# A change to a kernel

A Trainium2 kernel in raw Bass. Each change is traced through the code before it is run; then its result is given, and at the end why.

## The inputs

From the reference program:

~~~python
kernel_name = 'mk_dlrm_tower_d1_rec_r8_3f83d3'
~~~

The reference program's inputs, by name, type and shape:

~~~text
dense_ctx: float32 [1024, 16]
ids: int32 [1024, 32]
tbl_0: float32 [12500, 64]
tbl_1: float32 [125000, 64]
tbl_2: float32 [125000, 64]
tbl_3: float32 [1250, 64]
tbl_4: float32 [1250, 64]
tbl_5: float32 [125000, 64]
tbl_6: float32 [1000, 64]
tbl_7: float32 [1250, 64]
tbl_8: float32 [12500, 64]
tbl_9: float32 [12500, 64]
tbl_10: float32 [12500, 64]
tbl_11: float32 [1000, 64]
tbl_12: float32 [1250, 64]
tbl_13: float32 [1250, 64]
tbl_14: float32 [1250, 64]
tbl_15: float32 [12500, 64]
tbl_16: float32 [1000, 64]
tbl_17: float32 [1000, 64]
tbl_18: float32 [1250, 64]
tbl_19: float32 [1000, 64]
tbl_20: float32 [1000, 64]
tbl_21: float32 [1000, 64]
tbl_22: float32 [1000, 64]
tbl_23: float32 [1250, 64]
tbl_24: float32 [12500, 64]
tbl_25: float32 [1250, 64]
tbl_26: float32 [1250, 64]
tbl_27: float32 [12500, 64]
tbl_28: float32 [1250, 64]
tbl_29: float32 [1250, 64]
tbl_30: float32 [1000, 64]
tbl_31: float32 [1000, 64]
W_top1: float32 [208, 512]
b_top1: float32 [512]
W_top2: float32 [512, 256]
b_top2: float32 [256]
W_top3: float32 [256, 1]
L0_rec_W1: float32 [128, 1024]
L0_rec_b1: float32 [128]
L0_rec_W2: float32 [128, 2048]
L0_rec_b2: float32 [128]
~~~

## The kernel

This version passes the check below.

~~~python
from contextlib import ExitStack
import concourse.bass as bass
from concourse import mybir
F32 = mybir.dt.float32
F32R = mybir.dt.float32r
BF16 = mybir.dt.bfloat16
I32 = mybir.dt.int32
U32 = mybir.dt.uint32
ALU = mybir.AluOpType
ACT = mybir.ActivationFunctionType
AX_X = mybir.AxisListType.X
P = 128
FIELDS = 32
D = 64
NB = 1024
TILES = NB // P
DD = 4
N = DD * P
PER_TILE = D // DD
CHUNKS = TILES * PER_TILE
HID = 64
CIN = 128
DENSE = 16
TOP1, TOP2 = 512, 256
PARTS = 3
YS, XS = 4, 4
BETA = (31, 30, 16, 13)
B16 = 2
SPLIT = XS - 1
E_WHOLE = 3
WHOLE_RING = 10
RAW_RING = 10
PART_RING = 10
WHOLE = (YS - 1) + YS + E_WHOLE
L1_AT = YS - 1
PARTS_AFTER = 7
Y_FROM = (2, 3, 4)
L1_AFTER = (3, 3, 4, 4)
PAIRS = (YS - 1) * SPLIT + 1
GATHER_IN = PER_TILE - 3
EMB_TILES = 2
MT1, MT2 = TOP1 // P, TOP2 // P
HALF = 512
def whole_before(c):
    return c * WHOLE + YS
def dlrm_tower(nc, dense, ids, tables, W_top1, b_top1, W_top2, b_top2, W_top3,
               W1a, W1b, b1, W2, b2, identity, select, out):
    with ExitStack() as ctx:
        def sb(name, shape, dt=F32):
            return ctx.enter_context(nc.sbuf_tensor(name, shape, dt))
        def sem(name):
            return ctx.enter_context(nc.semaphore(name))
        idx = sb("idx", [P, TILES, FIELDS], I32)
        idxs = sb("idxs", [P, FIELDS], I32)
        land = sb("land", [P, FIELDS, D])
        emb = sb("emb", [P, FIELDS, EMB_TILES * D])
        ident = sb("ident", [P, P])
        sel = sb("sel", [PARTS * FIELDS, YS + 1, P], BF16)
        identb = sb("identb", [P, P], BF16)
        w1t = sb("w1t", [P, YS + 1, CIN])
        w2t = sb("w2t", [P, YS * XS, CIN])
        w16h = sb("w16h", [P, CIN], F32R)
        w16l = sb("w16l", [P, CIN], F32R)
        bias1 = sb("bias1", [P, 1])
        bias2 = sb("bias2", [P, 1])
        parts = sb("parts", [P, DD, PARTS, FIELDS], BF16)
        rest = sb("rest", [P, DD, FIELDS])
        stack = sb("stack", [PARTS * FIELDS, 2, N], BF16)
        bsb = sb("bsb", [P, 2, N])
        w2h = sb("w2h", [P, PAIRS, CIN], F32R)
        w2l = sb("w2l", [P, PAIRS, CIN], F32R)
        whole = sb("whole", [P, WHOLE_RING, N])
        raw = sb("raw", [P, RAW_RING, N])
        high = sb("high", [P, PART_RING, N], F32R)
        low = sb("low", [P, PART_RING, N], F32R)
        xr = sb("xr", [P, 2, XS, N])
        raw16 = sb("raw16", [FIELDS, N])
        p16 = sb("p16", [P, N], F32R)
        d1 = sb("d1", [P, N])
        d2 = sb("d2", [P, N])
        z1 = sb("z1", [P, TILES * N])
        z2 = sb("z2", [P, TILES * N])
        za = sb("za", [P, NB])
        zb = xr[:, 0, 0:NB // N, :].rearrange("p r n -> p (r n)")
        zo = raw[:, 0:NB // N, :].rearrange("p r n -> p (r n)")
        wt1 = sb("wt1", [P, 2, TOP1])
        wt2 = sb("wt2", [P, MT1, TOP2])
        wt3 = sb("wt3", [P, MT2])
        bt1 = sb("bt1", [P, MT1])
        bt2 = sb("bt2", [P, MT2])
        ysb = land[0:1, :, :].rearrange("p f d -> p (f d)")[:, 0:NB]
        h1, h2 = whole[:, 0:MT1, :], whole[:, MT1:MT1 + MT2, :]
        w1s = whole[:, WHOLE_RING - 3, :].rearrange("p (j o) -> p j o", o=CIN)
        sel32 = whole[0:PARTS * FIELDS, WHOLE_RING - 2:, :].rearrange("p r n -> p (r n)")[:, 0:(YS + 1) * P]\
            .rearrange("p (j n) -> p j n", n=P)
        ybank = ctx.enter_context(nc.psum_tensor("ybank", [P, YS + 1, N], F32))
        misc = ctx.enter_context(nc.psum_tensor("misc", [P, N], F32))
        acc2 = ctx.enter_context(nc.psum_tensor("acc2", [P, 2, N], F32))
        misc_b = misc[:, :].bitcast(BF16)
        def ytile(j, parity):
            return ybank[:, YS if j == 0 and parity else j, :]
        s_idx = sem("s_idx")
        s_const = sem("s_const")
        s_w = sem("s_w")
        s_top = sem("s_top")
        s_gath = sem("s_gath")
        s_rows = sem("s_rows")
        s_idxs = sem("s_idxs")
        s_zero = sem("s_zero")
        s_cast = sem("s_cast")
        s_w1 = sem("s_w1")
        s_w2 = sem("s_w2")
        s_hi = sem("s_hi")
        s_rest = sem("s_rest")
        s_mid = sem("s_mid")
        s_parts = sem("s_parts")
        s_tp = sem("s_tp")
        s_stack = sem("s_stack")
        s_bgen = sem("s_bgen")
        s_b = sem("s_b")
        s_y = sem("s_y")
        s_whole = sem("s_whole")
        s_raw16 = sem("s_raw16")
        s_high16 = sem("s_high16")
        s_p16 = sem("s_p16")
        s_raw = sem("s_raw")
        s_high = sem("s_high")
        s_low = sem("s_low")
        s_wused = sem("s_wused")
        s_sum1 = sem("s_sum1")
        s_pused = sem("s_pused")
        s_x = sem("s_x")
        s_shuf = sem("s_shuf")
        s_d1 = sem("s_d1")
        s_d2 = sem("s_d2")
        s_z1 = sem("s_z1")
        s_z2 = sem("s_z2")
        s_sumd = sem("s_sumd")
        s_zf = sem("s_zf")
        s_mm = sem("s_mm")
        s_act = sem("s_act")
        s_out = sem("s_out")
        block = ctx.enter_context(nc.Block())
        @block.sync
        def _(sp):
            sp.dma_start(idx[:, :, :], ids.rearrange("(t p) f -> p t f", p=P)).then_inc(s_idx, 16)
            sp.dma_start(ident[:, :], identity).then_inc(s_const, 16)
            sp.dma_start(sel32[:, :, :], select.rearrange("p (j n) -> p j n", n=P)).then_inc(s_const, 16)
            sp.dma_start(w1t[:, :, :], W1a.rearrange("p (t o) -> p t o", o=CIN)).then_inc(s_w, 16)
            sp.dma_start(w1s[:, :, :], W1b.rearrange("p (t o) -> p t o", o=CIN)).then_inc(s_w, 16)
            sp.dma_start(w2t[:, :, :], W2.rearrange("p (t o) -> p t o", o=CIN)).then_inc(s_w, 16)
            sp.dma_start(bias1[:, :], b1).then_inc(s_w, 16)
            sp.dma_start(bias2[:, :], b2).then_inc(s_w, 16)
            sp.wait_ge(s_zero, 3)
            z_rows = HID + CIN
            sp.dma_start(wt1[HID:P, 0, :], W_top1[0:HID, :]).then_inc(s_top, 16)
            sp.dma_start(wt1[:, 1, :], W_top1[HID:z_rows, :]).then_inc(s_top, 16)
            sp.dma_start(wt1[0:DENSE, 0, :], W_top1[z_rows:z_rows + DENSE, :]).then_inc(s_top, 16)
            sp.dma_start(wt2[:, :, :], W_top2.rearrange("(k p) n -> p k n", p=P)).then_inc(s_top, 16)
            sp.dma_start(wt3[:, :], W_top3).then_inc(s_top, 16)
            sp.dma_start(bt1[:, :], b_top1).then_inc(s_top, 16)
            sp.dma_start(bt2[:, :], b_top2).then_inc(s_top, 16)
            sp.dma_start(za[0:DENSE, :], dense).then_inc(s_top, 16)
            for t in range(EMB_TILES):
                sp.wait_ge(s_gath, 16 * FIELDS * (t + 1))
                sp.dma_start(emb[:, :, t * D:(t + 1) * D], land[:, :, :]).then_inc(s_rows, 16)
            with sp.Fori(EMB_TILES, TILES) as t:
                sp.wait_ge(s_gath, t * (16 * FIELDS) + 16 * FIELDS)
                sp.wait_ge(s_parts, t * PER_TILE - PER_TILE)
                sp.dma_start(emb[:, :, bass.ds(t % EMB_TILES * D, D)], land[:, :, :]).then_inc(s_rows, 16)
            sp.wait_ge(s_act, 2 * (MT1 + MT2 + 1))
            sp.dma_start(out.rearrange("b o -> o b"), ysb[0:1, :]).then_inc(s_out, 16)
            sp.wait_ge(s_out, 16)
        @block.gpsimd
        def _(pool):
            def gather(f):
                nc.gpsimd.indirect_dma_start(
                    land[:, f, :], None, tables[f],
                    bass.IndirectOffsetOnAxis(idxs[:, f:f + 1].bitcast(U32), 0)).then_inc(s_gath, 16)
            def next_rows(t):
                nc.gpsimd.tensor_copy(idxs[:, :], idx[:, t, :] if isinstance(t, int) else
                                      idx[:, bass.ds(t, 1), :].rearrange("p t f -> p (t f)")).then_inc(s_idxs, 1)
            def low_parts(c, tiles):
                for i in tiles:
                    pool.wait_ge(s_high, c * PAIRS + i + 1)
                    if not (isinstance(c, int) and c == 0 and i < PART_RING):
                        pool.wait_ge(s_pused, c * PAIRS + (i + 1 - PART_RING))
                    nc.gpsimd.tensor_tensor(low[:, i % PART_RING, :], raw[:, i % RAW_RING, :],
                                            high[:, i % PART_RING, :].bitcast(F32), ALU.subtract)\
                      .then_inc(s_low, 1)
            def iteration(c, fields):
                low_parts(c, range(PAIRS))
                for f in fields:
                    gather(f)
            pool.wait_ge(s_idx, 16)
            next_rows(0)
            pool.wait_ge(s_idxs, 1)
            for f in range(FIELDS):
                gather(f)
            def share(g):
                return range(min(g, GATHER_IN) * FIELDS // GATHER_IN, min(g + 1, GATHER_IN) * FIELDS // GATHER_IN)
            pool.wait_ge(s_rows, 16)
            next_rows(1)
            pool.wait_ge(s_idxs, 2)
            for g in range(PER_TILE):
                iteration(g, share(g))
            with pool.Fori(1, TILES - 1) as t:
                pool.wait_ge(s_rows, t * 16 + 16)
                next_rows(t + 1)
                pool.wait_ge(s_idxs, t + 2)
                for g in range(PER_TILE):
                    iteration(t * PER_TILE + g, share(g))
            with pool.Fori(CHUNKS - PER_TILE, CHUNKS) as c:
                iteration(c, ())
        def transpose_parts(pe, c):
            pe.wait_ge(s_parts, c + 1)
            for dd in range(DD):
                last = nc.tensor.transpose(misc_b[0:PARTS * FIELDS, dd * P:(dd + 1) * P],
                                           parts[:, dd, :, :].rearrange("p k f -> p (k f)"), identb[:, :])
            last.then_inc(s_tp, 1)
        def make_y(j, parity):
            nc.tensor.matmul(ytile(j, parity), sel[:, j, :], stack[:, parity, :],
                             start=True, stop=True).then_inc(s_y, 1)
        def make_b(pe, c, parity):
            pe.wait_ge(s_stack, c + 1)
            nc.tensor.matmul(misc[:, :], sel[:, YS, :], stack[:, parity, :],
                             start=True, stop=True).then_inc(s_bgen, 1)
        def use_whole(pe, before, k, psum, weights, start, stop=False):
            pe.wait_ge(s_whole, before + k + 1)
            nc.tensor.matmul(psum, weights, whole[:, (k - L1_AT) % WHOLE_RING, :], start=start, stop=stop)\
              .then_inc(s_wused, 1)
        def use_p16(pe, c):
            pe.wait_ge(s_p16, c + 1)
            nc.tensor.matmul(misc[:, :], w16h[:, :], p16[:, :], start=False, stop=False)
            nc.tensor.matmul(misc[:, :], w16l[:, :], p16[:, :], start=False, stop=True).then_inc(s_sum1, 1)
        def use_split(pe, c, k, psum, last=False):
            slot = k % PART_RING
            pe.wait_ge(s_high, c * PAIRS + k + 1)
            nc.tensor.matmul(psum, w2h[:, k, :], high[:, slot, :], start=False, stop=False)
            nc.tensor.matmul(psum, w2l[:, k, :], high[:, slot, :], start=False, stop=False)
            pe.wait_ge(s_low, c * PAIRS + k + 1)
            nc.tensor.matmul(psum, w2h[:, k, :], low[:, slot, :], start=False, stop=last)\
              .then_inc(s_pused, 1)
        @block.tensor
        def _(pe):
            pe.wait_ge(s_const, 32)
            pe.wait_ge(s_w, 16 * 5)
            pe.wait_ge(s_w1, 2)
            pe.wait_ge(s_w2, 6)
            pe.wait_ge(s_cast, 2)
            transpose_parts(pe, 0)
            make_b(pe, 0, 0)
            for j in range(YS):
                make_y(j, 0)
            pe.wait_ge(s_b, 1)
            for j in range(YS):
                use_whole(pe, -L1_AT, L1_AT + j, misc[:, :], w1t[:, j, :], start=(j == 0))
            use_p16(pe, 0)
            def use_last(c, parity):
                use_split(pe, c, PAIRS - 1, acc2[:, parity, :], last=True)
            def next_parts(c):
                pe.wait_ge(s_x, 2 * c)
                pe.wait_ge(s_d1, c)
                transpose_parts(pe, c)
            next_parts(1)
            def iteration(c, parity, last=False, last2=False, first=False):
                at = whole_before(c)
                sum2 = acc2[:, parity, :]
                if not last:
                    make_b(pe, c + 1, 1 - parity)
                    make_y(0, 1 - parity)
                if not first:
                    use_last(c - 1, 1 - parity)
                for j in range(1, YS):
                    if j == 1 and not (isinstance(c, int) and c < 2):
                        pe.wait_ge(s_d2, c - 1)
                    use_whole(pe, at, j - 1, sum2, w2t[:, j * XS, :], start=(j == 1))
                for j in range(1, YS):
                    for a in range(1, XS):
                        k = (j - 1) * SPLIT + a - 1
                        if not last:
                            if k in Y_FROM:
                                turn = Y_FROM.index(k) + 1
                                pe.wait_ge(s_raw, c * PAIRS + turn * SPLIT)
                                make_y(turn, 1 - parity)
                        use_split(pe, c, k, sum2)
                        if not last and k in L1_AFTER:
                            for i in [i for i in range(YS) if L1_AFTER[i] == k]:
                                if i == 0:
                                    pe.wait_ge(s_b, c + 2)
                                use_whole(pe, at, L1_AT + i, misc[:, :], w1t[:, i, :], start=(i == 0))
                            if k == L1_AFTER[-1]:
                                use_p16(pe, c + 1)
                        if not (last or last2) and k == PARTS_AFTER:
                            next_parts(c + 2)
                for a in range(E_WHOLE):
                    use_whole(pe, at, L1_AT + (0 if last else YS) + a, sum2, w2t[:, a, :], start=False)
            iteration(0, 0, first=True)
            iteration(1, 1)
            with pe.Fori(2, CHUNKS - 3, 2) as c:
                iteration(c, 0)
                iteration(c + 1, 1)
            iteration(CHUNKS - 2, 0, last2=True)
            iteration(CHUNKS - 1, 1, last=True)
            use_last(CHUNKS - 1, 1)
            pe.wait_ge(s_top, 16 * 8)
            n = 0
            for half in range(NB // HALF):
                cols = slice(half * HALF, (half + 1) * HALF)
                pe.wait_ge(s_zf, 2 * (half + 1))
                for m in range(MT1):
                    if n >= YS:
                        pe.wait_ge(s_act, n - YS + 1)
                    for k, z in enumerate((za, zb)):
                        last = nc.tensor.matmul(ybank[:, n % YS, :], wt1[:, k, m * P:(m + 1) * P], z[:, cols],
                                                start=(k == 0), stop=(k == 1))
                    last.then_inc(s_mm, 1)
                    n += 1
                for m in range(MT2):
                    pe.wait_ge(s_act, n)
                    for k in range(MT1):
                        last = nc.tensor.matmul(ybank[:, n % YS, :], wt2[:, k, m * P:(m + 1) * P],
                                                h1[:, k, :], start=(k == 0), stop=(k == MT1 - 1))
                    last.then_inc(s_mm, 1)
                    n += 1
                pe.wait_ge(s_act, n)
                for k in range(MT2):
                    last = nc.tensor.matmul(ybank[0:1, n % YS, :], wt3[:, k:k + 1], h2[:, k, :],
                                            start=(k == 0), stop=(k == MT2 - 1))
                last.then_inc(s_mm, 1)
                n += 1
        def chunk_rows(c):
            return emb[:, :, bass.ds(c % (EMB_TILES * PER_TILE) * DD, DD)].rearrange("p f d -> p d f")
        def split_high(act, c):
            act.wait_ge(s_rows, c // PER_TILE * 16 + 16)
            act.wait_ge(s_tp, c)
            nc.scalar.copy(parts[:, :, 0, :], chunk_rows(c)).then_inc(s_hi, 1)
        def split_middle(act, c):
            act.wait_ge(s_rest, c + 1)
            nc.scalar.copy(parts[:, :, 1, :], rest[:, :, :]).then_inc(s_mid, 1)
        def copy_stack(act, c, parity):
            act.wait_ge(s_tp, c + 1)
            nc.scalar.copy(stack[:, parity, :], misc_b[0:PARTS * FIELDS, 0:N]).then_inc(s_stack, 1)
        def copy_b(act, c, parity):
            act.wait_ge(s_bgen, c + 1)
            nc.scalar.copy(bsb[:, parity, :], misc[:, :]).then_inc(s_b, 1)
        def high_part(act, c, i):
            act.wait_ge(s_raw, c * PAIRS + i + 1)
            if not (isinstance(c, int) and c == 0 and i < PART_RING):
                act.wait_ge(s_pused, c * PAIRS + (i + 1 - PART_RING))
            nc.scalar.copy(high[:, i % PART_RING, :], raw[:, i % RAW_RING, :]).then_inc(s_high, 1)
        def high16(act, c):
            act.wait_ge(s_raw16, c + 1)
            if not (isinstance(c, int) and c == 0):
                act.wait_ge(s_sum1, c)
            nc.scalar.copy(p16[0:FIELDS, :], raw16[:, :]).then_inc(s_high16, 1)
        def relu_x(act, c, parity):
            act.wait_ge(s_sum1, c + 1)
            for half in range(2):
                nc.scalar.activation(xr[half * HID:(half + 1) * HID, parity, 0, :], misc[0:HID, :], ACT.Relu,
                                     bias=bias1[0:HID, :]).then_inc(s_x, 1)
        def relu_direct(act, c, parity):
            if parity == 0 and not (isinstance(c, int) and c == 0):
                act.wait_ge(s_z1, c // 2)
            nc.scalar.activation(d1[0:HID, :] if parity else d1[HID:P, :], misc[HID:P, :], ACT.Relu, bias=bias1[HID:P, :]).then_inc(s_d1, 1)
        def relu2(act, c, parity):
            act.wait_ge(s_pused, c * PAIRS + PAIRS)
            if not (isinstance(c, int) and c == 0):
                act.wait_ge(s_z2, c)
            nc.scalar.activation(d2[:, :], acc2[:, parity, :], ACT.Relu, bias=bias2[:, :]).then_inc(s_d2, 1)
        @block.scalar
        def _(act):
            act.wait_ge(s_const, 32)
            nc.scalar.copy(identb[:, :], ident[:, :]).then_inc(s_cast, 1)
            nc.scalar.copy(sel[:, :, :], sel32[:, :, :]).then_inc(s_cast, 1)
            act.wait_ge(s_w, 16 * 5)
            act.wait_ge(s_rows, 16)
            nc.scalar.copy(parts[:, :, 0, :], emb[:, :, 0:DD].rearrange("p f d -> p d f")).then_inc(s_hi, 1)
            split_middle(act, 0)
            copy_stack(act, 0, 0)
            copy_b(act, 0, 0)
            high16(act, 0)
            split_high(act, 1)
            split_middle(act, 1)
            relu_x(act, 0, 0)
            relu_direct(act, 0, 0)
            copy_stack(act, 1, 1)
            def iteration(c, parity, last1=False, last2=False, first=False):
                for i in range(PAIRS):
                    high_part(act, c, i)
                    if i == 1 and not last2:
                        split_high(act, c + 2)
                    if i == 2 and not first:
                        relu2(act, c - 1, 1 - parity)
                    if i == 0 and not last1:
                        copy_b(act, c + 1, 1 - parity)
                    if i == 8 and not last1:
                        high16(act, c + 1)
                    if i == 8 and not last2:
                        split_middle(act, c + 2)
                if not last1:
                    relu_x(act, c + 1, 1 - parity)
                    relu_direct(act, c + 1, 1 - parity)
                if not last2:
                    copy_stack(act, c + 2, parity)
            iteration(0, 0, first=True)
            iteration(1, 1)
            with act.Fori(2, CHUNKS - 3, 2) as c:
                iteration(c, 0)
                iteration(c + 1, 1)
            iteration(CHUNKS - 2, 0, last2=True)
            iteration(CHUNKS - 1, 1, last1=True, last2=True)
            relu2(act, CHUNKS - 1, 1)
            act.wait_ge(s_top, 16 * 8)
            n = 0
            for half in range(NB // HALF):
                cols = slice(half * HALF, (half + 1) * HALF)
                for m in range(MT1):
                    act.wait_ge(s_mm, n + 1)
                    nc.scalar.activation(h1[:, m, :], ybank[:, n % YS, :], ACT.Relu,
                                         bias=bt1[:, m:m + 1]).then_inc(s_act, 1)
                    n += 1
                for m in range(MT2):
                    act.wait_ge(s_mm, n + 1)
                    nc.scalar.activation(h2[:, m, :], ybank[:, n % YS, :], ACT.Relu,
                                         bias=bt2[:, m:m + 1]).then_inc(s_act, 1)
                    n += 1
                act.wait_ge(s_mm, n + 1)
                nc.scalar.copy(ysb[0:1, cols], ybank[0:1, n % YS, :]).then_inc(s_act, 1)
                n += 1
        def split_rest(dve, c):
            dve.wait_ge(s_hi, c + 1)
            nc.vector.tensor_tensor(rest[:, :, :], chunk_rows(c), parts[:, :, 0, :], ALU.subtract)\
              .then_inc(s_rest, 1)
        def split_low(dve, c):
            dve.wait_ge(s_mid, c + 1)
            nc.vector.tensor_tensor(parts[:, :, 2, :], rest[:, :, :], parts[:, :, 1, :], ALU.subtract)\
              .then_inc(s_parts, 1)
        def make_whole(dve, before, k, y, x, wait=True):
            if wait:
                dve.wait_ge(s_wused, before + k + 1 - WHOLE_RING)
            nc.vector.tensor_tensor(whole[:, (k - L1_AT) % WHOLE_RING, :], y, x, ALU.mult).then_inc(s_whole, 1)
        def products1(dve, c, parity, before, k, first=False):
            dve.wait_ge(s_b, c + 1)
            for j in range(YS):
                dve.wait_ge(s_y, YS * c + j + 1)
                if j == 0:
                    rows = slice(B16 * FIELDS, (B16 + 1) * FIELDS)
                    nc.vector.tensor_tensor(raw16[:, :], ytile(0, parity)[0:FIELDS, :], bsb[rows, parity, :],
                                            ALU.mult).then_inc(s_raw16, 1)
                if j == 2:
                    dve.wait_ge(s_high16, c + 1)
                    nc.vector.tensor_tensor(p16[FIELDS:2 * FIELDS, :], raw16[:, :], p16[0:FIELDS, :].bitcast(F32),
                                            ALU.subtract).then_inc(s_p16, 1)
                make_whole(dve, before, k + j, ytile(j, parity), bsb[:, parity, :],
                           wait=not isinstance(c, int) or c > 1)
        def make_split(dve, c, k, y, x):
            if not (isinstance(c, int) and c == 0 and k < RAW_RING):
                dve.wait_ge(s_low, c * PAIRS + (k + 1 - RAW_RING))
            nc.vector.tensor_tensor(raw[:, k % RAW_RING, :], y, x, ALU.mult).then_inc(s_raw, 1)
        def add_z(dve, c, z, d, ready, done, before):
            dve.wait_ge(ready, c + 1)
            if not isinstance(c, int) or before > 0:
                dve.wait_ge(done, before)
            here = z[:, bass.ds(c // PER_TILE * N, N)]
            nc.vector.tensor_tensor(here, here, d[:, :], ALU.add).then_inc(done, 1)
        @block.vector
        def _(dve):
            nc.vector.memset(p16[:, :].bitcast(F32), 0.0).then_inc(s_zero, 1)
            nc.vector.memset(za[:, :], 0.0).then_inc(s_zero, 1)
            nc.vector.memset(wt1[:, 0, :], 0.0).then_inc(s_zero, 1)
            nc.vector.memset(z1[:, :], 0.0).then_inc(s_zero, 1)
            nc.vector.memset(z2[:, :], 0.0).then_inc(s_zero, 1)
            dve.wait_ge(s_w, 16 * 5)
            nc.vector.tensor_tensor(w1t[:, 1:YS, :], w1t[:, 1:YS, :], w1s[:, 1:YS, :], ALU.add).then_inc(s_w1, 1)
            nc.vector.tensor_tensor(w1t[:, 0, :], w1t[:, 0, :], w1s[:, 0, :], ALU.add).then_inc(s_w1, 1)
            triples = w2t[:, XS:, :].rearrange("p (j a) o -> p j (a o)", a=XS)[:, :, CIN:]
            in_order = [(w[:, 0:PAIRS - 1, :].rearrange("p (j a) o -> p j (a o)", a=SPLIT), w[:, PAIRS - 1, :])
                        for w in (w2h, w2l)]
            sources = (triples, w2t[:, XS - 1, :], w1t[:, YS, :])
            highs, lows = in_order[0] + (w16h[:, :],), in_order[1] + (w16l[:, :],)
            for high_w, w in zip(highs, sources):
                nc.vector.tensor_copy(high_w, w).then_inc(s_w2, 1)
            dve.wait_ge(s_w2, 3)
            for low_w, high_w, w in zip(lows, highs, sources):
                nc.vector.tensor_tensor(low_w, w, high_w.bitcast(F32), ALU.subtract).then_inc(s_w2, 1)
            split_rest(dve, 0)
            split_low(dve, 0)
            dve.wait_ge(s_zero, 5)
            products1(dve, 0, 0, -L1_AT, L1_AT, first=True)
            split_rest(dve, 1)
            split_low(dve, 1)
            def iteration(c, parity, last1=False, last2=False, first=False):
                at = whole_before(c)
                dve.wait_ge(s_x, 2 * c + 2)
                dve.wait_ge(s_y, YS * c + YS)
                def shuffle(a):
                    nc.vector.stream_shuffle(xr[:, parity, a, :], xr[:, parity, 0, :],
                                             [(i + a) % FIELDS for i in range(FIELDS)]).then_inc(s_shuf, 1)
                for j in range(1, YS):
                    if j == YS - 1:
                        shuffle(1)
                    make_whole(dve, at, j - 1, ytile(j, parity), xr[:, parity, 0, :], wait=not first)
                for j in range(1, YS):
                    for a in range(1, XS):
                        if j == 1:
                            if a + 1 < XS:
                                shuffle(a + 1)
                            dve.wait_ge(s_shuf, c * SPLIT + a)
                        make_split(dve, c, (j - 1) * SPLIT + a - 1, ytile(j, parity), xr[:, parity, a, :])
                    if j == 2 and not last2:
                        split_rest(dve, c + 2)
                if not last1:
                    products1(dve, c + 1, 1 - parity, at, L1_AT)
                make_split(dve, c, PAIRS - 1, ytile(0, parity), xr[:, parity, XS - 1, :])
                if parity:
                    add_z(dve, c, z1, d1, s_d1, s_z1, c // 2)
                if not first:
                    add_z(dve, c - 1, z2, d2, s_d2, s_z2, c - 1)
                if not last2:
                    split_low(dve, c + 2)
                skip = 0 if last1 else YS
                for a in range(E_WHOLE):
                    make_whole(dve, at, L1_AT + skip + a, ytile(0, parity), xr[:, parity, a, :])
            iteration(0, 0, first=True)
            iteration(1, 1)
            with dve.Fori(2, CHUNKS - 3, 2) as c:
                iteration(c, 0)
                iteration(c + 1, 1)
            iteration(CHUNKS - 2, 0, last2=True)
            iteration(CHUNKS - 1, 1, last1=True, last2=True)
            def sum_d(z, rows, out, to, half):
                wide = slice(half * HALF * DD, (half + 1) * HALF * DD)
                return nc.vector.tensor_reduce(
                    out[to, half * HALF:(half + 1) * HALF].rearrange("p (t b) -> p t b", b=P),
                    z[rows, wide].rearrange("p (t d b) -> p t b d", d=DD, b=P), AX_X, ALU.add)
            direct, other = slice(HID, P), slice(0, HID)
            dve.wait_ge(s_low, CHUNKS * PAIRS)
            for half in range(NB // HALF):
                cols = slice(half * HALF, (half + 1) * HALF)
                if half:
                    add_z(dve, CHUNKS - 1, z2, d2, s_d2, s_z2, CHUNKS - 1)
                dve.wait_ge(s_z1, CHUNKS // 2)
                sum_d(z1, direct, za, direct, half).then_inc(s_sumd, 1)
                sum_d(z1, other, zo, direct, half).then_inc(s_sumd, 1)
                dve.wait_ge(s_sumd, 2 * half + 2)
                nc.vector.tensor_tensor(za[direct, cols], za[direct, cols], zo[direct, cols], ALU.add)\
                  .then_inc(s_zf, 1)
                dve.wait_ge(s_z2, CHUNKS if half else CHUNKS - 1)
                sum_d(z2, slice(0, P), zb, slice(0, P), half).then_inc(s_zf, 1)
def kernel(**inputs):
    import numpy as np
    import concourse.bacc as bacc
    from concourse.bass_utils import run_bass_kernel_spmd
    select = np.zeros((PARTS * FIELDS, YS + 1, 4, FIELDS), np.float32)
    for j in range(YS + 1):
        for q in range(4):
            turn = BETA[q] if j == YS else 4 * j + 16 * (q // 2)
            for i in range(FIELDS):
                select[(i + turn) % FIELDS::FIELDS, j, q, i] = 1.0
    def pair_rows(q, i, j, a):
        y = (i + 4 * j + 16 * (q // 2)) % FIELDS
        return (32 * (q % 2) + (i + a) % FIELDS, y)
    q, i = (v.reshape(-1) for v in np.meshgrid(np.arange(4), np.arange(FIELDS), indexing="ij"))
    w1 = np.asarray(inputs["L0_rec_W1"]).reshape(CIN, FIELDS, FIELDS)
    w2 = np.asarray(inputs["L0_rec_W2"]).reshape(CIN, HID, FIELDS)
    w1a = np.zeros((P, YS + 1, CIN), w1.dtype)
    w1b = np.zeros((P, YS, CIN), w1.dtype)
    for j in range(YS):
        y, b = (i + 4 * j + 16 * (q // 2)) % FIELDS, (i + np.array(BETA)[q]) % FIELDS
        w1a[:, j], w1b[:, j] = w1[:, y, b].T, w1[:, b, y].T
    w1b[B16 * FIELDS:(B16 + 1) * FIELDS, 0] = 0
    first = np.arange(FIELDS)
    for half in range(2):
        w1a[half * FIELDS:(half + 1) * FIELDS, YS] = w1[:, first, (first + 16) % FIELDS].T
    w2p = np.stack([w2[(slice(None), *pair_rows(q, i, j, a))].T for j in range(YS) for a in range(XS)], axis=1)
    arrays = {f"tbl_{f}": np.ascontiguousarray(inputs[f"tbl_{f}"]) for f in range(FIELDS)}
    for name in ("ids", "W_top1", "W_top2"):
        arrays[name] = np.ascontiguousarray(inputs[name])
    arrays["dense"] = np.ascontiguousarray(np.asarray(inputs["dense_ctx"]).T)
    for name, parts in (("b_top1", MT1), ("b_top2", MT2), ("W_top3", MT2), ("L0_rec_b1", 1), ("L0_rec_b2", 1)):
        arrays[name] = np.ascontiguousarray(np.asarray(inputs[name]).reshape(parts, P).T)
    arrays["W1a"], arrays["W1b"], arrays["W2"] = w1a.reshape(P, -1), w1b.reshape(P, -1), w2p.reshape(P, -1)
    arrays["identity"] = np.eye(P, dtype=np.float32)
    arrays["select"] = select.reshape(PARTS * FIELDS, (YS + 1) * P)
    nc = bacc.Bacc("TRN2", target_bir_lowering=False, num_devices=1)
    aps = {name: nc.dram_tensor(f"in_{name}", a.shape, mybir.dt.from_np(a.dtype), kind="ExternalInput").ap()
           for name, a in arrays.items()}
    out = nc.dram_tensor("out", (NB, 1), F32, kind="ExternalOutput").ap()
    dlrm_tower(nc, aps["dense"], aps["ids"], [aps[f"tbl_{f}"] for f in range(FIELDS)],
               aps["W_top1"], aps["b_top1"], aps["W_top2"], aps["b_top2"], aps["W_top3"],
               aps["W1a"], aps["W1b"], aps["L0_rec_b1"], aps["W2"], aps["L0_rec_b2"],
               aps["identity"], aps["select"], out)
    r = run_bass_kernel_spmd(nc, [{f"in_{name}": a for name, a in arrays.items()}], core_ids=[0])
    return r.results[0]["out"]
~~~

## The check

Each version is built for the chip and then run in the instruction-level simulator with its race detector on. The run must end, and the outputs must be finite and agree with the reference within bounds. A version can fail by a data race, a semaphore race, a deadlock, NaN or inf, wrong values, a read of memory that it has not written, or a refusal by the build. The simulator fills memory that was never written with NaN and refuses most reads of bytes that still belong to an earlier tile.

## Change 1, to the kernel above

~~~diff
--- before.py
+++ after.py
@@ -26,17 +26,18 @@
 YS, XS = 4, 4
 BETA = (31, 30, 16, 13)
 B16 = 2
-SPLIT = XS - 1
+SPLITS = ((1, 0), (1, 1), (1, 2), (1, 3), (2, 1), (2, 2), (2, 3), (3, 1), (3, 2), (3, 3), (0, 3))
+PAIRS = len(SPLITS)
+LAST_OF = (None, 3, 6, 9)
 E_WHOLE = 3
-WHOLE_RING = 10
-RAW_RING = 10
-PART_RING = 10
-WHOLE = (YS - 1) + YS + E_WHOLE
-L1_AT = YS - 1
-PARTS_AFTER = 7
-Y_FROM = (2, 3, 4)
-L1_AFTER = (3, 3, 4, 4)
-PAIRS = (YS - 1) * SPLIT + 1
+WHOLE = 2 + YS + E_WHOLE
+WHOLE_RING = 9
+RAW_RING = 11
+PART_RING = 11
+L1_AT = 2
+PARTS_AFTER = 8
+Y_FROM = (None, 4, 5, 6)
+L1_AFTER = (4, 4, 6, 6)
 GATHER_IN = PER_TILE - 3
 EMB_TILES = 2
 MT1, MT2 = TOP1 // P, TOP2 // P
@@ -65,7 +66,8 @@
         bias2 = sb("bias2", [P, 1])
         parts = sb("parts", [P, DD, PARTS, FIELDS], BF16)
         rest = sb("rest", [P, DD, FIELDS])
-        stack = sb("stack", [PARTS * FIELDS, 2, N], BF16)
+        stack_raw = sb("stack_raw", [P, 2, N], BF16)
+        stack = stack_raw[0:PARTS * FIELDS, :, :]
         bsb = sb("bsb", [P, 2, N])
         w2h = sb("w2h", [P, PAIRS, CIN], F32R)
         w2l = sb("w2l", [P, PAIRS, CIN], F32R)
@@ -74,7 +76,9 @@
         high = sb("high", [P, PART_RING, N], F32R)
         low = sb("low", [P, PART_RING, N], F32R)
         xr = sb("xr", [P, 2, XS, N])
-        raw16 = sb("raw16", [FIELDS, N])
+        at_low, at_high = slice(64, 96), slice(96, P)
+        in16 = slice(64, P)
+        raw16 = stack_raw[at_high, :, :].rearrange("p s n -> p (s n)").bitcast(F32)
         p16 = sb("p16", [P, N], F32R)
         d1 = sb("d1", [P, N])
         d2 = sb("d2", [P, N])
@@ -82,7 +86,7 @@
         z2 = sb("z2", [P, TILES * N])
         za = sb("za", [P, NB])
         zb = xr[:, 0, 0:NB // N, :].rearrange("p r n -> p (r n)")
-        zo = raw[:, 0:NB // N, :].rearrange("p r n -> p (r n)")
+        zo = xr[:, 0, NB // N:, :].rearrange("p r n -> p (r n)")
         wt1 = sb("wt1", [P, 2, TOP1])
         wt2 = sb("wt2", [P, MT1, TOP2])
         wt3 = sb("wt3", [P, MT2])
@@ -151,7 +155,7 @@
             sp.dma_start(w2t[:, :, :], W2.rearrange("p (t o) -> p t o", o=CIN)).then_inc(s_w, 16)
             sp.dma_start(bias1[:, :], b1).then_inc(s_w, 16)
             sp.dma_start(bias2[:, :], b2).then_inc(s_w, 16)
-            sp.wait_ge(s_zero, 3)
+            sp.wait_ge(s_zero, 2)
             z_rows = HID + CIN
             sp.dma_start(wt1[HID:P, 0, :], W_top1[0:HID, :]).then_inc(s_top, 16)
             sp.dma_start(wt1[:, 1, :], W_top1[HID:z_rows, :]).then_inc(s_top, 16)
@@ -231,8 +235,8 @@
               .then_inc(s_wused, 1)
         def use_p16(pe, c):
             pe.wait_ge(s_p16, c + 1)
-            nc.tensor.matmul(misc[:, :], w16h[:, :], p16[:, :], start=False, stop=False)
-            nc.tensor.matmul(misc[:, :], w16l[:, :], p16[:, :], start=False, stop=True).then_inc(s_sum1, 1)
+            nc.tensor.matmul(misc[:, :], w16h[in16, :], p16[in16, :], start=False, stop=False)
+            nc.tensor.matmul(misc[:, :], w16l[in16, :], p16[in16, :], start=False, stop=True).then_inc(s_sum1, 1)
         def use_split(pe, c, k, psum, last=False):
             slot = k % PART_RING
             pe.wait_ge(s_high, c * PAIRS + k + 1)
@@ -246,7 +250,7 @@
             pe.wait_ge(s_const, 32)
             pe.wait_ge(s_w, 16 * 5)
             pe.wait_ge(s_w1, 2)
-            pe.wait_ge(s_w2, 6)
+            pe.wait_ge(s_w2, 10)
             pe.wait_ge(s_cast, 2)
             transpose_parts(pe, 0)
             make_b(pe, 0, 0)
@@ -271,28 +275,25 @@
                     make_y(0, 1 - parity)
                 if not first:
                     use_last(c - 1, 1 - parity)
-                for j in range(1, YS):
-                    if j == 1 and not (isinstance(c, int) and c < 2):
-                        pe.wait_ge(s_d2, c - 1)
-                    use_whole(pe, at, j - 1, sum2, w2t[:, j * XS, :], start=(j == 1))
-                for j in range(1, YS):
-                    for a in range(1, XS):
-                        k = (j - 1) * SPLIT + a - 1
-                        if not last:
-                            if k in Y_FROM:
-                                turn = Y_FROM.index(k) + 1
-                                pe.wait_ge(s_raw, c * PAIRS + turn * SPLIT)
-                                make_y(turn, 1 - parity)
-                        use_split(pe, c, k, sum2)
-                        if not last and k in L1_AFTER:
-                            for i in [i for i in range(YS) if L1_AFTER[i] == k]:
-                                if i == 0:
-                                    pe.wait_ge(s_b, c + 2)
-                                use_whole(pe, at, L1_AT + i, misc[:, :], w1t[:, i, :], start=(i == 0))
-                            if k == L1_AFTER[-1]:
-                                use_p16(pe, c + 1)
-                        if not (last or last2) and k == PARTS_AFTER:
-                            next_parts(c + 2)
+                if not (isinstance(c, int) and c < 2):
+                    pe.wait_ge(s_d2, c - 1)
+                for j in range(2, YS):
+                    use_whole(pe, at, j - 2, sum2, w2t[:, j * XS, :], start=(j == 2))
+                for k in range(PAIRS - 1):
+                    if not last and k in Y_FROM:
+                        j = Y_FROM.index(k)
+                        pe.wait_ge(s_raw, c * PAIRS + (LAST_OF[j] + 1))
+                        make_y(j, 1 - parity)
+                    use_split(pe, c, k, sum2)
+                    if not last and k in L1_AFTER:
+                        for i in [i for i in range(YS) if L1_AFTER[i] == k]:
+                            if i == 0:
+                                pe.wait_ge(s_b, c + 2)
+                            use_whole(pe, at, L1_AT + i, misc[:, :], w1t[:, i, :], start=(i == 0))
+                        if k == L1_AFTER[-1]:
+                            use_p16(pe, c + 1)
+                    if not (last or last2) and k == PARTS_AFTER:
+                        next_parts(c + 2)
                 for a in range(E_WHOLE):
                     use_whole(pe, at, L1_AT + (0 if last else YS) + a, sum2, w2t[:, a, :], start=False)
             iteration(0, 0, first=True)
@@ -353,7 +354,7 @@
             act.wait_ge(s_raw16, c + 1)
             if not (isinstance(c, int) and c == 0):
                 act.wait_ge(s_sum1, c)
-            nc.scalar.copy(p16[0:FIELDS, :], raw16[:, :]).then_inc(s_high16, 1)
+            nc.scalar.copy(p16[at_high, :], raw16).then_inc(s_high16, 1)
         def relu_x(act, c, parity):
             act.wait_ge(s_sum1, c + 1)
             for half in range(2):
@@ -446,11 +447,11 @@
                 dve.wait_ge(s_y, YS * c + j + 1)
                 if j == 0:
                     rows = slice(B16 * FIELDS, (B16 + 1) * FIELDS)
-                    nc.vector.tensor_tensor(raw16[:, :], ytile(0, parity)[0:FIELDS, :], bsb[rows, parity, :],
+                    nc.vector.tensor_tensor(raw16, ytile(0, parity)[0:FIELDS, :], bsb[rows, parity, :],
                                             ALU.mult).then_inc(s_raw16, 1)
                 if j == 2:
                     dve.wait_ge(s_high16, c + 1)
-                    nc.vector.tensor_tensor(p16[FIELDS:2 * FIELDS, :], raw16[:, :], p16[0:FIELDS, :].bitcast(F32),
+                    nc.vector.tensor_tensor(p16[at_low, :], raw16, p16[at_high, :].bitcast(F32),
                                             ALU.subtract).then_inc(s_p16, 1)
                 make_whole(dve, before, k + j, ytile(j, parity), bsb[:, parity, :],
                            wait=not isinstance(c, int) or c > 1)
@@ -466,7 +467,6 @@
             nc.vector.tensor_tensor(here, here, d[:, :], ALU.add).then_inc(done, 1)
         @block.vector
         def _(dve):
-            nc.vector.memset(p16[:, :].bitcast(F32), 0.0).then_inc(s_zero, 1)
             nc.vector.memset(za[:, :], 0.0).then_inc(s_zero, 1)
             nc.vector.memset(wt1[:, 0, :], 0.0).then_inc(s_zero, 1)
             nc.vector.memset(z1[:, :], 0.0).then_inc(s_zero, 1)
@@ -474,19 +474,19 @@
             dve.wait_ge(s_w, 16 * 5)
             nc.vector.tensor_tensor(w1t[:, 1:YS, :], w1t[:, 1:YS, :], w1s[:, 1:YS, :], ALU.add).then_inc(s_w1, 1)
             nc.vector.tensor_tensor(w1t[:, 0, :], w1t[:, 0, :], w1s[:, 0, :], ALU.add).then_inc(s_w1, 1)
-            triples = w2t[:, XS:, :].rearrange("p (j a) o -> p j (a o)", a=XS)[:, :, CIN:]
-            in_order = [(w[:, 0:PAIRS - 1, :].rearrange("p (j a) o -> p j (a o)", a=SPLIT), w[:, PAIRS - 1, :])
-                        for w in (w2h, w2l)]
-            sources = (triples, w2t[:, XS - 1, :], w1t[:, YS, :])
-            highs, lows = in_order[0] + (w16h[:, :],), in_order[1] + (w16l[:, :],)
-            for high_w, w in zip(highs, sources):
-                nc.vector.tensor_copy(high_w, w).then_inc(s_w2, 1)
-            dve.wait_ge(s_w2, 3)
-            for low_w, high_w, w in zip(lows, highs, sources):
-                nc.vector.tensor_tensor(low_w, w, high_w.bitcast(F32), ALU.subtract).then_inc(s_w2, 1)
+            runs = [(0, XS, XS), (LAST_OF[1] + 1, 2 * XS + 1, 3), (LAST_OF[2] + 1, 3 * XS + 1, 3), (PAIRS - 1, XS - 1, 1)]
+            for to, t, size in runs:
+                nc.vector.tensor_copy(w2h[:, to:to + size, :], w2t[:, t:t + size, :]).then_inc(s_w2, 1)
+            nc.vector.tensor_copy(w16h[in16, :], w1t[in16, YS, :]).then_inc(s_w2, 1)
+            dve.wait_ge(s_w2, len(runs) + 1)
+            for to, t, size in runs:
+                nc.vector.tensor_tensor(w2l[:, to:to + size, :], w2t[:, t:t + size, :],
+                                        w2h[:, to:to + size, :].bitcast(F32), ALU.subtract).then_inc(s_w2, 1)
+            nc.vector.tensor_tensor(w16l[in16, :], w1t[in16, YS, :], w16h[in16, :].bitcast(F32),
+                                    ALU.subtract).then_inc(s_w2, 1)
             split_rest(dve, 0)
             split_low(dve, 0)
-            dve.wait_ge(s_zero, 5)
+            dve.wait_ge(s_zero, 4)
             products1(dve, 0, 0, -L1_AT, L1_AT, first=True)
             split_rest(dve, 1)
             split_low(dve, 1)
@@ -497,18 +497,17 @@
                 def shuffle(a):
                     nc.vector.stream_shuffle(xr[:, parity, a, :], xr[:, parity, 0, :],
                                              [(i + a) % FIELDS for i in range(FIELDS)]).then_inc(s_shuf, 1)
-                for j in range(1, YS):
-                    if j == YS - 1:
-                        shuffle(1)
-                    make_whole(dve, at, j - 1, ytile(j, parity), xr[:, parity, 0, :], wait=not first)
-                for j in range(1, YS):
-                    for a in range(1, XS):
-                        if j == 1:
-                            if a + 1 < XS:
-                                shuffle(a + 1)
-                            dve.wait_ge(s_shuf, c * SPLIT + a)
-                        make_split(dve, c, (j - 1) * SPLIT + a - 1, ytile(j, parity), xr[:, parity, a, :])
-                    if j == 2 and not last2:
+                make_split(dve, c, 0, ytile(1, parity), xr[:, parity, 0, :])
+                make_whole(dve, at, 0, ytile(2, parity), xr[:, parity, 0, :], wait=not first)
+                shuffle(1)
+                make_whole(dve, at, 1, ytile(3, parity), xr[:, parity, 0, :], wait=not first)
+                for k, (j, a) in enumerate(SPLITS[1:-1], 1):
+                    if j == 1:
+                        if a + 1 < XS:
+                            shuffle(a + 1)
+                        dve.wait_ge(s_shuf, c * (XS - 1) + a)
+                    make_split(dve, c, k, ytile(j, parity), xr[:, parity, a, :])
+                    if k == LAST_OF[2] and not last2:
                         split_rest(dve, c + 2)
                 if not last1:
                     products1(dve, c + 1, 1 - parity, at, L1_AT)
@@ -535,7 +534,6 @@
                     out[to, half * HALF:(half + 1) * HALF].rearrange("p (t b) -> p t b", b=P),
                     z[rows, wide].rearrange("p (t d b) -> p t b d", d=DD, b=P), AX_X, ALU.add)
             direct, other = slice(HID, P), slice(0, HID)
-            dve.wait_ge(s_low, CHUNKS * PAIRS)
             for half in range(NB // HALF):
                 cols = slice(half * HALF, (half + 1) * HALF)
                 if half:
@@ -571,8 +569,8 @@
         w1a[:, j], w1b[:, j] = w1[:, y, b].T, w1[:, b, y].T
     w1b[B16 * FIELDS:(B16 + 1) * FIELDS, 0] = 0
     first = np.arange(FIELDS)
-    for half in range(2):
-        w1a[half * FIELDS:(half + 1) * FIELDS, YS] = w1[:, first, (first + 16) % FIELDS].T
+    for part in (2, 3):
+        w1a[part * FIELDS:(part + 1) * FIELDS, YS] = w1[:, first, (first + 16) % FIELDS].T
     w2p = np.stack([w2[(slice(None), *pair_rows(q, i, j, a))].T for j in range(YS) for a in range(XS)], axis=1)
     arrays = {f"tbl_{f}": np.ascontiguousarray(inputs[f"tbl_{f}"]) for f in range(FIELDS)}
     for name in ("ids", "W_top1", "W_top2"):
~~~

### Trace

1. The hunks in order.
- Constants: PAIRS 10→11, with (1,0) now split. WHOLE = 2+4+3 = 9, WHOLE_RING 9, RAW_RING and PART_RING 11, L1_AT 2, new Y_FROM, L1_AFTER and PARTS_AFTER.
- `stack_raw` [128,2,512] bf16: `stack` is rows 0–95, `raw16` is rows 96–127 viewed as fp32.
- `zo` moves from `raw` to `xr[:,0,2:4]`.
- The p16 memset goes, and s_zero waits become 2 and 4.
- use_p16 contracts over rows 64–127.
- s_w2 target becomes 10.
- PE pair loop is flattened.
- high16 and products1 change partitions.
- Weight splitting uses `runs`.
- DVE iteration is reordered.
- The wait `s_low >= CHUNKS*PAIRS` is removed.
- Host w1a rows for YS move to parts 2 and 3.

2. Space. In bytes per partition:
- idx 1024, idxs 128, land 8192, emb 16384: 25728.
- ident 512, sel 1280, identb 256, w1t 2560, w2t 8192, w16h/l 1024: 39552.
- biases 8, parts 768, rest 512, stack_raw 2048, bsb 4096, w2h/l 11264: 58248.
- whole 18432, raw/high/low 3·11·2048 = 67584: 144264.
- xr 16384, p16 2048, d1/d2 4096, z1/z2 32768, za 4096: 203656.
- wt1 and wt2 8192, wt3/bt1/bt2 32: 211880.

The Trainium skill (SBUF) gives about 208 KiB usable, 212992. Roughly 1.1 KB remains, and padding five tiny tensors to 32 bytes adds about 120. It fits, narrowly. A separate raw16 would have overrun.

3. Weights against pairs. `runs` = (0,4,4), (4,9,3), (7,13,3), (10,3,1). With t = 4j+a, k=0..3 is (1,0..3), k=4..6 is (2,1..3), k=7..9 is (3,1..3), k=10 is (0,3). This equals SPLITS. The unsplit products are t = 8, 12 and 0, 1, 2: sixteen in all. s_w2 gets 4+1, DVE waits 5, then 4+1 more, and PE waits 10. Counts agree.

4. Whole ring. Slot is (k−2)%9. The prologue fills slots 0–3 as g=0..3. Iteration 0 (at=4) writes k=0,1 to slots 7,8 as g=4,5, next L1 to 0–3 as g=6..9, E to 4–6 as g=10..12. Iteration 1 (at=13): k=0 waits wused ≥ 13+1−9 = 5, exactly the use of g=4 in slot 7. k=2 of at=13 waits 7, the use of g=6. Does products1(1), which has no wait, overwrite g=0..3 too early? It follows `wait_ge(s_x, 2)`, which follows s_sum1=1, after all four prologue matmuls. In the last chunk E uses k=2..4, slots 0–2, waiting on the preceding chunk's k=2..4. Closed.

5. Aliases in `whole`. w1s is slot 6 and sel32 is slots 7–8 (640 of 1024 columns). Slots 7 and 8 are first overwritten in iteration 0, after s_x, itself behind ACT's casts and PE's `wait_ge(s_cast, 2)`. Slot 6 was read by the s_w1 additions, which PE awaited before leading to s_x. h1 takes slots 0–3, h2 4–5, written after PE's final uses.

6. Split rings. With ring = PAIRS = 11, make_split(c,k) waits s_low 11c+k−10, the previous chunk's same k. high_part and low_parts wait the matching s_pused. For c=0 all eleven slots are fresh, and `k < RAW_RING` covers k=10. For c=1, k=10 waits 11, which use_last(0) supplies at the head of PE iteration 1, before its splits. No cycle.

7. PE bank reuse. make_y(1) before k=4 waits s_raw 11c+4, after (1,3), the last read of bank 1. make_y(2) waits 11c+7, after (2,3). make_y(3) waits 11c+10. Unsplit reads of banks 2 and 3 are earlier DVE instructions. Bank 0 or 4 is rewritten after PE has consumed the previous user's E products. The flattened code retains `wait_ge(s_d2, c-1)` before the start=True at j=2.

8. Deadlock in a middle chunk. DVE emits k=0..9 needing only previous-chunk low. products1(c+1) needs copy_b at ACT i=0 and y from PE k=4,5,6. PE uses L1 items 0,1 after k=4: make_y(1) has been issued. Items 2,3 come after k=6, with make_y(2) and (3) issued. p16 needs high16 at ACT i=8, behind raw k≤8, all emitted before products1. Then next_parts(c+2) at k=8 needs relu_x(c+1) (after use_p16 at k=6 and high_part 10) and split_low(c+2). The latter needs s_mid at i=8, from split_rest emitted after k=6. None needs PE k=9. Every wait has an earlier supplier.

9. p16 operands. DVE writes raw16 (rows 96–127) from PSUM rows 0–31 and bsb rows 64–95: one PSUM input, one SBUF. The subtraction reads raw16 and p16[at_high], both starting at 96, so the Trainium skill's (VectorE) hang condition of two SBUF inputs in different quadrants does not arise. Output starts at 64. The bitcast view is 1024 bf16 = 512 fp32 contiguous. PE reads only rows 64–127 of p16, w16h and w16l, all written: high rows by ACT, low by DVE, weights by DVE. Rows 0–63 stay unwritten and unread, so the missing memset brings no NaN. Host rows match: ones for low and high both hold W1 of pair (first, first+16). A 64-row operand at 64 sits on 32-row strips.

10. p16 reuse. high16(c) waits s_sum1 ≥ c. The low rows follow s_high16. raw16 of the next chunk is written after DVE itself waited on s_high16. ACT's stack writes touch rows 0–95 only, disjoint from raw16.

11. Zero counts. The memset order is za, wt1, z1, z2. SP needs the first two: 2. DVE waits 4 before z is touched. Exact.

12. Removed s_low wait. It guarded `zo` in raw. Now zo covers xr[:,0,2:4], and only DVE reads them. The last parity-0 reader is chunk 126: split k=10 reads row 3, E reads row 2. Is the overwrite ordered beyond queue order? Iteration 127's add_z(126) waits s_d2 = 127, through relu2(126) and use_last(126), behind those products. zb uses rows 0–1, disjoint. za and zo both start at 64. The tail's ybank writes wait s_zf, after DVE's last bank reads. Nothing else depended on the removed wait.

13. DVE shuffles. shuffle(1) precedes k=1, which waits s_shuf 3c+1; later shuffles precede their waits by one product. xr row 0 is rewritten by relu_x(c+1) after s_sum1 c+2, behind chunk c−1's E uses, and hence behind its reads.

14. Forecast: a pass. The riskiest access is raw16 in stack_raw together with p16 without its memset; `p16[in16, :]` with both halves written before s_p16 closes it. The residual risk is the roughly 1 KB SBUF margin, then the operand rules for a 64-row float32r matmul at partition 64.

Verdict before the run: it passes the check (chance of passing: 86 in 100).

### Result

The version passed the check.

## Why change 1 passed

A near version deadlocked:

~~~text
DeadlockException: Deadlock detected!
simulate(): machine quiescent with 45 timeline(s) still parked — deadlock:
  core 0 I-227: parked on SemWait { wait: SyncWait { sync_type: semaphore, id: 125, ant_name: Some("s_high"), wait_mode: sem_ge_imm, wait_value: Some(11), wait_reg: None }, receive_overhead_ns: 35 }
  core 0 I-2371: parked on SemWait { wait: SyncWait { sync_type: semaphore, id: 120, ant_name: Some("s_whole"), wait_mode: sem_ge_imm, wait_value: Some(10), wait_reg: None }, receive_overhead_ns: 29 }
  core 0 I-3067: parked on SemWait { wait: SyncWait { sync_type: semaphore, id: 124, ant_name: Some("s_raw"), wait_mode: sem_ge_imm, wait_value: S
~~~

From that version to this one:

~~~diff
--- before.py
+++ after.py
@@ -38,5 +38,5 @@
 PARTS_AFTER = 8
 Y_FROM = (None, 4, 5, 6)
-L1_AFTER = (4, 4, 5, 5)
+L1_AFTER = (4, 4, 6, 6)
 GATHER_IN = PER_TILE - 3
 EMB_TILES = 2
~~~

The easiest place to break is the PE order of `make_y(3)` and the layer-1 uses of the next chunk. In the PE loop, `make_y` runs at `k in Y_FROM`, before `use_split`, and the layer-1 products are consumed after it at `k in L1_AFTER`. Item 3 is `ytile(3)` times `bsb`, so DVE makes it only once `make_y(3)` has run. `Y_FROM = (None, 4, 5, 6)` puts that at k=6, and `L1_AFTER = (4, 4, 6, 6)` consumes items 2 and 3 after k=6.

The near version had `(4, 4, 5, 5)`. In chunk 0 PE then reaches item 3 at k=5: `before + k + 1` = 4+5+1 = 10, which is the parked `s_whole` wait of 10. DVE must supply it, but `products1(1)` needs `s_y` ≥ 8 first, which comes from `make_y(3)` queued behind PE's own wait. Likely as a consequence, `make_split` k=10 never issues: Pool's `s_high` ≥ 11 fits `low_parts(0)` at i=10, and the truncated `s_raw` entry is likely ACT's `high_part`. The rule comes from the code: an in-order engine must not wait on a product whose input it issues later. The message confirms the counts 10 and 11; its printed part does not reach DVE's wait on `s_y`.

The trace in hindsight. The forecast was right. Step 8 decided it: "Items 2,3 come after k=6, with make_y(2) and (3) issued". One claim in step 8 is false: k=0..9 "needing only previous-chunk low". In a middle chunk DVE also waits `s_x` ≥ 2c+2, `s_y` ≥ 4c+4, `s_shuf` 3c+1 to 3c+3, in both `make_whole` calls `s_wused` and, between k=6 and k=7, `s_hi` ≥ c+3 in `split_rest(dve, c + 2)`; all have earlier suppliers, so the finding stands. The other numbers recount, including 211880 bytes. Step 14 ranks raw16 and p16 riskiest, while the near run broke at the step 8 order. The pass settles that the build accepts the SBUF total and the 64-row float32r matmul at partition 64; it settles nothing on the chip.

To carry over. When a change moves the pair indices at which one engine produces tiles and consumes what another engine makes from them, check for each item that its producer index is not later than its consumer index, counting which comes first inside the shared index.
